# A change to a kernel

A Trainium2 kernel in raw Bass. Each change is traced through the code before it is run; then its result is given, and at the end why.

## The inputs

The reference program's inputs, by name, type and shape:

~~~text
r_dense_x: float32 [512, 128]
ids: int32 [512, 26]
tbl_0: float32 [1250, 128]
tbl_1: float32 [12500, 128]
tbl_2: float32 [1250, 128]
tbl_3: float32 [1000, 128]
tbl_4: float32 [1250, 128]
tbl_5: float32 [1250, 128]
tbl_6: float32 [125000, 128]
tbl_7: float32 [12500, 128]
tbl_8: float32 [1250, 128]
tbl_9: float32 [1000, 128]
tbl_10: float32 [1000, 128]
tbl_11: float32 [1250, 128]
tbl_12: float32 [1000, 128]
tbl_13: float32 [12500, 128]
tbl_14: float32 [12500, 128]
tbl_15: float32 [12500, 128]
tbl_16: float32 [12500, 128]
tbl_17: float32 [1250, 128]
tbl_18: float32 [12500, 128]
tbl_19: float32 [12500, 128]
tbl_20: float32 [1250, 128]
tbl_21: float32 [1250, 128]
tbl_22: float32 [1000, 128]
tbl_23: float32 [1250, 128]
tbl_24: float32 [1250, 128]
tbl_25: float32 [1000, 128]
W_top1: float32 [479, 512]
b_top1: float32 [512]
W_top2: float32 [512, 256]
b_top2: float32 [256]
W_top3: float32 [256, 1]
~~~

## The kernel

This version passes the check below.

~~~python
from contextlib import ExitStack
import concourse.bass as bass
from concourse import mybir
F32 = mybir.dt.float32
F32R = mybir.dt.float32r
I32 = mybir.dt.int32
ALU = mybir.AluOpType
ACT = mybir.ActivationFunctionType
P = 128
TILES = 4
BATCH = TILES * P
FIELDS = 26
SLOTS = FIELDS + 1
D = 128
VOCAB = [1250, 12500, 1250, 1000, 1250, 1250, 125000, 12500, 1250, 1000, 1000, 1250, 1000,
         12500, 12500, 12500, 12500, 1250, 12500, 12500, 1250, 1250, 1000, 1250, 1250, 1000]
LOOK_FIELDS = [3, 9, 10, 12, 22, 25, 0, 2, 4, 5]
GATHER_FIELDS = [f for f in range(FIELDS) if f not in LOOK_FIELDS]
NL = len(LOOK_FIELDS)
NG = len(GATHER_FIELDS)
DENSE = NL
SLOT_FIELDS = LOOK_FIELDS + [FIELDS] + GATHER_FIELDS
CHUNKS = [-(-VOCAB[f] // P) for f in LOOK_FIELDS]
MAX_CHUNKS = max(CHUNKS)
CHUNK_KINDS = sorted(set(CHUNKS))
COUPLES = NL // 2
STEPS = [CHUNKS[2 * j] for j in range(COUPLES)]
STEP0 = [sum(STEPS[:j]) for j in range(COUPLES + 1)]
RING = 7
ACT_COUPLES = [1, 2, 3]
DVE_STEPS = [STEPS[j] - (j in ACT_COUPLES) for j in range(COUPLES)]
DVE_STEP0 = [sum(DVE_STEPS[:j]) for j in range(COUPLES + 1)]
ACT_STEP0 = [STEP0[j] - DVE_STEP0[j] for j in range(COUPLES + 1)]
WIDE_PLACE = [0, 1, 2, 3, 0]
WIDE_OWN = 2
FIRST_COPIED = 8
COPY_CHUNKS = 8
HEAD_STEPS = 4
LEAD_STEPS = 3
assert all(CHUNKS[2 * j] == CHUNKS[2 * j + 1] for j in range(COUPLES))
ARENA = 58
PLACE = [0, 8, 16, 24, 32, 40, 48, 0, 10, 20]
FREED_BY = [None] * 7 + [0, 1, 1]
for _i in range(7, NL):
    _last = max(f for f in range(7) if PLACE[f] < PLACE[_i] + CHUNKS[_i] and PLACE[_i] < PLACE[f] + CHUNKS[f])
    assert FREED_BY[_i] == _last // 2
GROUP = 4
NGROUPS = NG // GROUP
H1 = 512
H2 = 256
N1 = H1 // P
N2 = H2 // P
HALF = N1 // 2
JQ = P // 4
QB = JQ // 2
PACKS = [
    (16, 0, [(1, 0, 11), (0, 1, 16)]),
    (8, 0, [(1, 0, 8), (0, 1, 8)]),
    (4, 0, [(8, 8, 3), (1, 0, 4), (0, 1, 4)]),
    (24, 16, [(1, 0, 3), (0, 1, 8)]),
    (2, 0, [(4, 4, 6), (1, 0, 2), (0, 1, 2)]),
    (1, 0, [(2, 2, 13)]),
    (26, 24, [(0, 1, 2)]),
]
PACK_ENDS = [0, 2, 6]
DOTS = [(16, 11, 1), (4, 12, 3), (1, 3, len(PACKS))]
def pack_order():
    order = []
    for g0, f0, dims in PACKS:
        box = [(f0, g0)]
        for step_g, step_f, count in dims:
            box = [(f + n * step_f, g + n * step_g) for f, g in box for n in range(count)]
        order += box
    return order
PAIRS = SLOTS * (SLOTS - 1) // 2
assert sorted(pack_order()) == [(f, g) for f in range(SLOTS) for g in range(f + 1, SLOTS)]
PAIR_CHUNKS = -(-PAIRS // P)
def pack_count(dims):
    n = 1
    for _, _, count in dims:
        n *= count
    return n
for _c, _end in enumerate(PACK_ENDS):
    assert sum(pack_count(dims) for _, _, dims in PACKS[:_end + 1]) >= min(PAIRS, (_c + 1) * P)
def turn_index(t, g):
    return 1 + t * NGROUPS + g
def build(nc, ids_gather, ids_look, x, tables, looks, w1, b1, w2, b2, w3, out):
    with ExitStack() as ctx:
        def sb(name, shape, dt=F32):
            return ctx.enter_context(nc.sbuf_tensor(name, shape, dt))
        def sem(name):
            return ctx.enter_context(nc.semaphore(name))
        ident = sb("ident", [P, P])
        zeros = sb("zeros", [P, P])
        row_ids = sb("row_ids", [P, len(CHUNK_KINDS), MAX_CHUNKS])
        minus_ids = sb("minus_ids", [P, len(CHUNK_KINDS), MAX_CHUNKS])
        ids_rows = sb("ids_rows", [P, TILES * NG], I32)
        ids_wide = sb("ids_wide", [P, WIDE_OWN, 2 * BATCH], I32)
        with nc.sbuf_tensor("table", [P, ARENA, D], F32) as table:
            pass
        low = sb("low", [P, ARENA, D], F32R)
        high = sb("high", [P, ARENA, D], F32R)
        onehot = sb("onehot", [P, RING, 2 * BATCH], F32R)
        rows = sb("rows", [P, TILES * NG, D])
        x_rows = sb("x_rows", [P, TILES, D])
        dense = sb("dense", [P, BATCH])
        vecs = sb("vecs", [P, BATCH // 2, SLOTS, 2])
        dots = sb("dots", [P, SLOTS, 32])
        pairs = sb("pairs", [P, PAIR_CHUNKS * P])
        pairs_t = sb("pairs_t", [P, PAIR_CHUNKS, P])
        w1_sb = sb("w1_sb", [P, PAIR_CHUNKS + 1, H1])
        w2_sb = sb("w2_sb", [P, N1, H2])
        w3_sb = sb("w3_sb", [P, N2])
        b1_sb = sb("b1_sb", [P, N1])
        b2_sb = sb("b2_sb", [P, N2])
        h1 = sb("h1", [P, N1, P])
        h2 = sb("h2", [P, N2, P])
        y = x_rows[0:1, :, :].rearrange("p t d -> p (t d)")
        turn_ps = ctx.enter_context(nc.psum_tensor("turn_ps", [P, 2, 512], F32))
        gram_ps = ctx.enter_context(nc.psum_tensor("gram_ps", [P, 2, 512], F32))
        look_ps = ctx.enter_context(nc.psum_tensor("look_ps", [P, 4, 512], F32))
        ids_landed = sem("ids_landed")
        wide_landed = [sem(f"wide_landed{j}") for j in range(COUPLES)]
        head_landed = [sem(f"head_landed{i}") for i in range(2)]
        high_head = sem("high_head")
        low_head = sem("low_head")
        table_landed = [sem(f"table_landed{i}") for i in range(NL)]
        x_landed, w1_landed, w2_landed, small_landed = sem("x_landed"), sem("w1_landed"), sem("w2_landed"), sem("small_landed")
        rows_landed = [[sem(f"rows_landed{t}_{g}") for g in range(NGROUPS)] for t in range(TILES)]
        blank = sem("blank")
        consts_ready = sem("consts_ready")
        zeros_ready = sem("zeros_ready")
        high_ready = sem("high_ready")
        high_copied = sem("high_copied")
        low_ready = sem("low_ready")
        hot_ready = sem("hot_ready")
        hot_act = sem("hot_act")
        minus_ready = sem("minus_ready")
        apart_ready = sem("apart_ready")
        step_used = sem("step_used")
        look_saved = sem("look_saved")
        last_look_saved = sem("last_look_saved")
        turned = sem("turned")
        turn_saved = sem("turn_saved")
        gram_done = sem("gram_done")
        dots_ready = sem("dots_ready")
        pairs_packed = sem("pairs_packed")
        pairs_turned = sem("pairs_turned")
        pairs_saved = [sem("pairs_saved_act"), sem("pairs_saved_dve")]
        h1_done = sem("h1_done")
        h1_saved = [sem("h1_saved_dve"), sem("h1_saved_act")]
        h2_done = sem("h2_done")
        h2_saved = [sem("h2_saved_dve"), sem("h2_saved_act")]
        y_done = sem("y_done")
        y_saved = sem("y_saved")
        out_landed = sem("out_landed")
        def part(arena, i):
            return arena[:, PLACE[i]:PLACE[i] + CHUNKS[i], :]
        def copied(i):
            return (gram_ps, turn_ps)[i % 2][:].rearrange("p b (k d) -> p (b k) d", d=D)[:, 0:min(CHUNKS[i], COPY_CHUNKS), :]
        def head(arena, i):
            return part(arena, i)[:, 0:HEAD_STEPS, :]
        def rest(arena, i):
            return part(arena, i)[:, HEAD_STEPS:, :]
        def wide(j):
            place = WIDE_PLACE[j]
            if place < WIDE_OWN:
                return ids_wide[:, place, :]
            first = (TILES - 1) * NG + (place - WIDE_OWN) * (2 * BATCH // D)
            return rows[:, first:first + 2 * BATCH // D, :].rearrange("p n d -> p (n d)").bitcast(I32)
        def kind(j):
            return CHUNK_KINDS.index(STEPS[j])
        def h1_cols(n):
            return look_ps[:, 2 + n // HALF, (n % HALF) * P:(n % HALF + 1) * P]
        def turned_pairs(c):
            return look_ps[:, 1 - c % 2, (2 + c // 2) * P:(3 + c // 2) * P]
        def tile_vecs(t, slots):
            return vecs[:, t * P // 2:(t + 1) * P // 2, slots, :]
        block = ctx.enter_context(nc.Block())
        @block.sync
        def _(sp):
            def wide_dma(j):
                if j == COUPLES - 1:
                    sp.wait_ge(hot_ready, DVE_STEP0[1])
                sp.dma_start(wide(j),
                             ids_look[j * 2 * BATCH:(j + 1) * 2 * BATCH].rearrange("(o n) -> o n", o=1)
                             .to_broadcast([P, 2 * BATCH])).then_inc(wide_landed[j], 16)
            def table_dma(i):
                if FREED_BY[i] is not None:
                    sp.wait_ge(step_used, STEP0[FREED_BY[i] + 1])
                sp.dma_start(part(table, i), looks[i].rearrange("(p k) d -> p k d", p=P)
                             ).then_inc(table_landed[i], 16)
            sp.dma_start(ids_rows[:], ids_gather).then_inc(ids_landed, 16)
            wide_dma(0)
            for i in range(2):
                sp.dma_start(head(table, i), looks[i].rearrange("(p k) d -> p k d", p=P)[:, 0:HEAD_STEPS, :]
                             ).then_inc(head_landed[i], 16)
            for i in range(2):
                sp.dma_start(rest(table, i), looks[i].rearrange("(p k) d -> p k d", p=P)[:, HEAD_STEPS:, :]
                             ).then_inc(table_landed[i], 16)
            wide_dma(1)
            table_dma(2)
            table_dma(3)
            sp.dma_start(x_rows[:], x.rearrange("(t p) d -> p t d", p=P)).then_inc(x_landed, 16)
            table_dma(4)
            wide_dma(2)
            table_dma(5)
            table_dma(6)
            wide_dma(3)
            table_dma(7)
            table_dma(8)
            table_dma(9)
            wide_dma(4)
            sp.dma_start(w1_sb[:].rearrange("p c n -> p (c n)"), w1).then_inc(w1_landed, 16)
            sp.dma_start(b1_sb[:], b1).then_inc(small_landed, 16)
            sp.dma_start(b2_sb[:], b2).then_inc(small_landed, 16)
            sp.dma_start(w3_sb[:], w3).then_inc(small_landed, 16)
            sp.dma_start(w2_sb[:], w2.rearrange("(n p) m -> p n m", p=P)).then_inc(w2_landed, 16)
            sp.wait_ge(y_saved, TILES)
            sp.dma_start(out.rearrange("b o -> o b"), y).then_inc(out_landed, 16)
            sp.wait_ge(out_landed, 16)
        @block.gpsimd
        def _(pool):
            for n, chunks in enumerate(CHUNK_KINDS):
                nc.gpsimd.iota(row_ids[:, n, 0:chunks], pattern=[[1, chunks]], base=0, channel_multiplier=chunks,
                               allow_small_or_imprecise_dtypes=True).then_inc(consts_ready, 1)
            nc.gpsimd.memset(ident[:], 0.0).then_inc(blank, 1)
            pool.wait_ge(blank, 1)
            nc.gpsimd.affine_select(out=ident[:], in_=ident[:], compare_op=ALU.not_equal, fill=1.0, base=0,
                                    pattern=[[-1, P]], channel_multiplier=1).then_inc(consts_ready, 1)
            pool.wait_ge(ids_landed, 16)
            for t in range(TILES):
                if t == TILES - 1:
                    pool.wait_ge(hot_ready, DVE_STEP0[4])
                    pool.wait_ge(hot_act, ACT_STEP0[4])
                for i in range(NG):
                    nc.gpsimd.indirect_dma_start(
                        rows[:, t * NG + i, :], None, tables[GATHER_FIELDS[i]],
                        bass.IndirectOffsetOnAxis(ap=ids_rows[:, t * NG + i:t * NG + i + 1], axis=0)
                    ).then_inc(rows_landed[t][i // GROUP], 16)
        @block.tensor
        def _(pe):
            part_of_code = ExitStack()
            def go_on(name):
                part_of_code.close()
                part_of_code.enter_context(nc.body(name, valid_engines=[mybir.EngineType.PE]))
            def hop(name):
                pe.br(f"{name}_pad")
                go_on(f"{name}_back")
            def pad(name):
                pe.br(f"{name}_over")
                go_on(f"{name}_pad")
                pe.wait_ge(zeros_ready, 1)
                pe.br(f"{name}_back")
                go_on(f"{name}_over")
            def look_up(j):
                if j >= 2:
                    pe.wait_ge(look_saved, j - 1)
                head = HEAD_STEPS if j == 0 else LEAD_STEPS
                order = [(f, name, k) for name in ("high", "low") for f in range(2) for k in range(head)]
                if j > 0:
                    order[:2 * head] = [(f, "high", k) for k in range(head) for f in range(2)]
                order += [(f, name, k) for k in range(head, STEPS[j]) for f in range(2) for name in ("high", "low")]
                for f, name, k in order:
                    i = 2 * j + f
                    if f == 0 and name == "high":
                        if k < DVE_STEPS[j]:
                            pe.wait_ge(hot_ready, DVE_STEP0[j] + k + 1)
                        else:
                            pe.wait_ge(hot_act, ACT_STEP0[j + 1])
                    if j == 0 and k == 0:
                        pe.wait_ge(high_head if name == "high" else low_head, i + 1)
                    if k == (HEAD_STEPS if j == 0 else 0):
                        pe.wait_ge(high_ready if name == "high" else low_ready, i + 1)
                    weights = part(high if name == "high" else low, i)[:, k, :]
                    mm = nc.tensor.matmul(look_ps[:, j % 2 * 2 + f, :], weights,
                                          onehot[:, (STEP0[j] + k) % RING, f * BATCH:(f + 1) * BATCH],
                                          start=(name == "high" and k == 0),
                                          stop=(name == "low" and k == STEPS[j] - 1))
                    if f == 1 and name == "low":
                        mm.then_inc(step_used, 1)
                    if j == COUPLES - 1 and f == 1 and name == "low" and k % 2 == 1 and k < 2 * NGROUPS:
                        turn(0, k // 2)
                    if j == COUPLES - 1 and f == 1 and name == "low" and k == STEPS[j] - 2:
                        hop("tile0")
            def turn_x():
                pe.wait_ge(x_landed, 16)
                for i in range(TILES):
                    mm = nc.tensor.transpose(turn_ps[:, 0, i * P:(i + 1) * P], x_rows[:, i, :], ident[:])
                mm.then_inc(turned, 1)
            def turn(t, g):
                n = turn_index(t, g)
                pe.wait_ge(turn_saved, n - 1)
                pe.wait_ge(rows_landed[t][g], 16 * GROUP)
                for i in range(GROUP):
                    mm = nc.tensor.transpose(turn_ps[:, n % 2, i * P:(i + 1) * P],
                                             rows[:, t * NG + g * GROUP + i, :], ident[:])
                mm.then_inc(turned, 1)
            def gram(t, b, pad_at=None):
                if b == 0:
                    pe.wait_ge(turn_saved, turn_index(t, NGROUPS - 1) + 1)
                    if t > 0:
                        pe.wait_ge(dots_ready, t * len(DOTS))
                for q in range(QB):
                    if q == pad_at:
                        pad(f"gram{t}_{b}")
                    for j in range(4):
                        s = t * P + j * JQ + b * QB + q
                        v = vecs[:, s // 2, :, s % 2]
                        mm = nc.tensor.matmul(gram_ps[32 * j:32 * j + SLOTS, b, q * SLOTS:(q + 1) * SLOTS],
                                              v, v, start=True, stop=True)
                if b == 1:
                    mm.then_inc(gram_done, 1)
            def layer1_dense(t, n0=0, n1=N1):
                if t > 0:
                    pe.wait_ge(h1_saved[0], t * HALF)
                    pe.wait_ge(h1_saved[1], t * HALF)
                for n in range(n0, n1):
                    nc.tensor.matmul(h1_cols(n), w1_sb[:, PAIR_CHUNKS, n * P:(n + 1) * P],
                                     dense[:, t * P:(t + 1) * P], start=(n % HALF == 0), stop=False,
                                     skip_group_check=True)
            def turn_pairs(t, c):
                pe.wait_ge(pairs_packed, t * PAIR_CHUNKS + c + 1)
                if c == 0 and t > 0:
                    pe.wait_ge(h2_saved[1], t)
                if c == 1 and t > 0:
                    pe.wait_ge(y_saved, t)
                if c == 2:
                    pe.wait_ge(pairs_saved[0], t * 2 + 1)
                nc.tensor.transpose(turned_pairs(c), pairs[:, c * P:(c + 1) * P], ident[:]).then_inc(pairs_turned, 1)
            def layer1_pairs(t, c, n0=0, n1=N1):
                if c < 2:
                    pe.wait_ge(pairs_saved[0], t * 2 + c + 1)
                else:
                    pe.wait_ge(pairs_saved[1], t + 1)
                for n in range(n0, n1):
                    mm = nc.tensor.matmul(h1_cols(n), w1_sb[:, c, n * P:(n + 1) * P],
                                          pairs_t[:, c, :], start=False, stop=(c == PAIR_CHUNKS - 1),
                                          skip_group_check=True)
                    if c == PAIR_CHUNKS - 1 and n % HALF == HALF - 1:
                        mm.then_inc(h1_done, 1)
            def layer2(t, m):
                for n in range(N1):
                    if m == 0:
                        pe.wait_ge(h1_saved[n // HALF], t * HALF + n % HALF + 1)
                    mm = nc.tensor.matmul(look_ps[:, m, 0:P], w2_sb[:, n, m * P:(m + 1) * P],
                                          h1[:, n, :], start=(n == 0), stop=(n == N1 - 1))
                mm.then_inc(h2_done, 1)
            def layer2_both(t):
                for n in range(N1):
                    pe.wait_ge(h1_saved[n // HALF], t * HALF + n % HALF + 1)
                    for m in range(N2):
                        mm = nc.tensor.matmul(look_ps[:, m, 0:P], w2_sb[:, n, m * P:(m + 1) * P],
                                              h1[:, n, :], start=(n == 0), stop=(n == N1 - 1))
                        if n == N1 - 1:
                            mm.then_inc(h2_done, 1)
            def layer3(t):
                if t > 0:
                    pe.wait_ge(y_saved, t)
                for m in range(N2):
                    pe.wait_ge(h2_saved[m], t + 1)
                    mm = nc.tensor.matmul(look_ps[0:1, 0, P:2 * P], w3_sb[:, m:m + 1], h2[:, m, :],
                                          start=(m == 0), stop=(m == N2 - 1))
                mm.then_inc(y_done, 1)
            def keep_clock(count):
                for _ in range(count):
                    nc.tensor.matmul(look_ps[:, 2, 0:4 * SLOTS], zeros[:], zeros[:, 0:4 * SLOTS],
                                     start=True, stop=True)
            pe.wait_ge(zeros_ready, 1)
            keep_clock(12)
            pe.wait_ge(wide_landed[0], 16)
            keep_clock(3)
            pe.wait_ge(head_landed[0], 16)
            keep_clock(2)
            look_up(0)
            pe.wait_ge(consts_ready, len(CHUNK_KINDS) + 1)
            turn_x()
            for j in range(1, COUPLES):
                look_up(j)
            turn(1, 0)
            turn(1, 1)
            pe.wait_ge(look_saved, COUPLES)
            pe.wait_ge(last_look_saved, 1)
            gram(0, 0)
            pad("tile0")
            turn(1, 2)
            hop("pairs0")
            gram(0, 1)
            pe.wait_ge(w1_landed, 16)
            layer1_dense(0)
            pad("pairs0")
            turn_pairs(0, 0)
            turn(1, 3)
            turn_pairs(0, 1)
            layer1_pairs(0, 0)
            turn_pairs(0, 2)
            layer1_pairs(0, 1)
            layer1_pairs(0, 2)
            gram(1, 0)
            pe.wait_ge(w2_landed, 16)
            layer2(0, 0)
            layer2(0, 1)
            gram(1, 1)
            turn(2, 0)
            layer1_dense(1)
            layer3(0)
            hop("gram2_0")
            turn_pairs(1, 0)
            turn_pairs(1, 1)
            turn(2, 1)
            layer1_pairs(1, 0)
            turn_pairs(1, 2)
            turn(2, 2)
            layer1_pairs(1, 1)
            layer1_pairs(1, 2)
            turn(2, 3)
            pad("gram2_0")
            layer2(1, 0)
            hop("gram2_1")
            gram(2, 0)
            pad("gram2_1")
            layer2(1, 1)
            gram(2, 1)
            layer1_dense(2)
            turn_pairs(2, 0)
            layer3(1)
            turn(3, 0)
            turn_pairs(2, 1)
            layer1_pairs(2, 0)
            turn_pairs(2, 2)
            layer1_pairs(2, 1)
            hop("gram3_0")
            layer1_pairs(2, 2)
            turn(3, 1)
            layer2(2, 0)
            layer2(2, 1)
            turn(3, 2)
            layer3(2)
            hop("gram3_1")
            turn(3, 3)
            gram(3, 0, pad_at=QB // 2)
            gram(3, 1)
            pad("gram3_1")
            layer1_dense(3, 0, N1 - 1)
            turn_pairs(3, 0)
            layer1_dense(3, N1 - 1, N1)
            layer1_pairs(3, 0, 0, HALF)
            turn_pairs(3, 1)
            layer1_pairs(3, 0, HALF, N1)
            turn_pairs(3, 2)
            layer1_pairs(3, 1)
            layer1_pairs(3, 2)
            layer2_both(3)
            layer3(3)
            pe.br("tensor_end")
            part_of_code.close()
            nc.switch_bb("tensor_end")
        @block.vector
        def _(dve):
            copy = nc.vector.tensor_copy
            def subtract(out, a, b):
                return nc.vector.tensor_tensor(out, a, b, ALU.subtract)
            def make_low(i):
                if i < FIRST_COPIED:
                    dve.wait_ge(high_ready, i + 1)
                    subtract(part(low, i), part(table, i), part(high, i).bitcast(F32)).then_inc(low_ready, 1)
                    return
                dve.wait_ge(high_copied, i - FIRST_COPIED + 1)
                n = min(CHUNKS[i], COPY_CHUNKS)
                ins = subtract(part(low, i)[:, 0:n, :], part(table, i)[:, 0:n, :], copied(i))
                if n < CHUNKS[i]:
                    ins = subtract(part(low, i)[:, n:, :], part(table, i)[:, n:, :], part(high, i)[:, n:, :].bitcast(F32))
                ins.then_inc(low_ready, 1)
            def make_hot(j, k):
                if k == 0:
                    dve.wait_ge(wide_landed[j], 16)
                q = STEP0[j] + k
                if q >= RING:
                    dve.wait_ge(step_used, q - RING + 1)
                nc.vector.tensor_scalar(onehot[:, q % RING, :], wide(j),
                                        row_ids[:, kind(j), k:k + 1], None, ALU.is_equal).then_inc(hot_ready, 1)
            def pack(t):
                dve.wait_ge(gram_done, t + 1)
                done = at = 0
                for piece, (first, count, until) in enumerate(DOTS):
                    products = gram_ps[:, :, 0:QB * SLOTS].rearrange("p h (q g) -> p g h q", g=SLOTS)
                    nc.vector.transpose(dots[:, first:first + count, :], products[:, first:first + count]
                                        ).then_inc(dots_ready, 1)
                    dve.wait_ge(dots_ready, t * len(DOTS) + piece + 1)
                    for m in range(done, until):
                        g, f, dims = PACKS[m]
                        n = pack_count(dims)
                        src = bass.AP(tensor=dots[:].tensor, offset=g * 32 + f,
                                      ap=[[SLOTS * 32, P]] + [[32 * step_g + step_f, count]
                                                              for step_g, step_f, count in dims])
                        names = "abc"[:len(dims)]
                        dst = pairs[:, at:at + n]
                        if len(dims) > 1:
                            dst = dst.rearrange(f"p ({' '.join(names)}) -> p {' '.join(names)}",
                                                **{a: d[2] for a, d in zip(names, dims)})
                        ins = copy(dst, src)
                        if m in PACK_ENDS:
                            ins.then_inc(pairs_packed, 1)
                        at += n
                    done = until
            def save_pairs(t):
                dve.wait_ge(pairs_turned, (t + 1) * PAIR_CHUNKS)
                copy(pairs_t[:, 2, :], turned_pairs(2)).then_inc(pairs_saved[1], 1)
            def save_h1(t):
                dve.wait_ge(h1_done, t * 2 + 1)
                for n in range(HALF):
                    nc.vector.tensor_scalar(h1[:, n, :], h1_cols(n), b1_sb[:, n:n + 1],
                                            0.0, ALU.add, ALU.max).then_inc(h1_saved[0], 1)
            def save_h2(t):
                dve.wait_ge(h2_done, t * 2 + 1)
                nc.vector.tensor_scalar(h2[:, 0, :], look_ps[:, 0, 0:P], b2_sb[:, 0:1], 0.0, ALU.add,
                                        ALU.max).then_inc(h2_saved[0], 1)
            nc.vector.memset(zeros[:], 0.0).then_inc(zeros_ready, 1)
            nc.vector.memset(pairs[:, PAIRS:], 0.0)
            dve.wait_ge(consts_ready, len(CHUNK_KINDS))
            for n, chunks in enumerate(CHUNK_KINDS):
                nc.vector.tensor_scalar(minus_ids[:, n, 0:chunks], row_ids[:, n, 0:chunks], -1.0, None, ALU.mult
                                        ).then_inc(minus_ready, 1)
            for k in range(HEAD_STEPS):
                make_hot(0, k)
            for i in range(2):
                dve.wait_ge(high_head, i + 1)
                subtract(head(low, i), head(table, i), head(high, i).bitcast(F32)).then_inc(low_head, 1)
            make_hot(0, HEAD_STEPS)
            for i in range(2):
                dve.wait_ge(high_ready, i + 1)
                subtract(rest(low, i), rest(table, i), rest(high, i).bitcast(F32)).then_inc(low_ready, 1)
            for k in range(HEAD_STEPS + 1, STEPS[0]):
                make_hot(0, k)
            for j in range(1, COUPLES):
                make_hot(j, 0)
                make_hot(j, 1)
                make_low(2 * j)
                make_hot(j, 2)
                make_low(2 * j + 1)
                for k in range(LEAD_STEPS, DVE_STEPS[j]):
                    make_hot(j, k)
            dve.wait_ge(step_used, STEP0[COUPLES])
            copy(vecs[:, :, NL - 1, :], look_ps[:, (COUPLES - 1) % 2 * 2 + 1, :].rearrange("p (b o) -> p b o", o=2)
                 ).then_inc(last_look_saved, 1)
            dve.wait_ge(small_landed, 48)
            for t in range(TILES):
                pack(t)
                save_pairs(t)
                save_h1(t)
                save_h2(t)
        @block.scalar
        def _(act):
            copy = nc.scalar.copy
            def make_high(i):
                act.wait_ge(table_landed[i], 16)
                copy(part(high, i), part(table, i)).then_inc(high_ready, 1)
            def copy_high(i):
                act.wait_ge(high_ready, i + 1)
                if i - 2 >= FIRST_COPIED:
                    act.wait_ge(low_ready, i - 1)
                if i % 2 == 1:
                    act.wait_ge(turn_saved, 1)
                    act.wait_ge(hot_act, ACT_STEP0[COUPLES])
                n = min(CHUNKS[i], COPY_CHUNKS)
                copy(copied(i), part(high, i)[:, 0:n, :].bitcast(F32)).then_inc(high_copied, 1)
            def make_hot(j):
                k = DVE_STEPS[j]
                q = STEP0[j] + k
                m = ACT_STEP0[j]
                apart = turn_ps[:].rearrange("p b n -> p (b n)")
                if m == 0:
                    act.wait_ge(minus_ready, len(CHUNK_KINDS))
                    act.wait_ge(turn_saved, 1)
                else:
                    act.wait_ge(hot_act, m)
                act.wait_ge(wide_landed[j], 16)
                nc.scalar.activation(apart, wide(j), ACT.Abs,
                                     bias=minus_ids[:, kind(j), k:k + 1]).then_inc(apart_ready, 1)
                act.wait_ge(apart_ready, m + 1)
                act.wait_ge(step_used, q - RING + 1)
                nc.scalar.activation(onehot[:, q % RING, :], apart, ACT.Relu, bias=1.0, scale=-1.0
                                     ).then_inc(hot_act, 1)
            def save_look(j):
                act.wait_ge(step_used, STEP0[j + 1])
                b = j % 2 * 2
                if j < COUPLES - 1:
                    copy(vecs[:, :, 2 * j:2 * j + 2, :], look_ps[:, b:b + 2, :].rearrange("p f (b o) -> p b f o", o=2)
                         ).then_inc(look_saved, 1)
                else:
                    copy(vecs[:, :, 2 * j, :], look_ps[:, b, :].rearrange("p (b o) -> p b o", o=2)).then_inc(look_saved, 1)
            def save_x():
                act.wait_ge(turned, 1)
                copy(dense[:], turn_ps[:, 0, :])
                copy(vecs[:, :, DENSE, :], turn_ps[:, 0, :].rearrange("p (b o) -> p b o", o=2)).then_inc(turn_saved, 1)
            def save_turn(t, g):
                n = turn_index(t, g)
                s = NL + 1 + g * GROUP
                act.wait_ge(turned, n + 1)
                copy(tile_vecs(t, slice(s, s + GROUP)),
                     turn_ps[:, n % 2, :].rearrange("p (s b o) -> p b s o", s=GROUP, o=2)).then_inc(turn_saved, 1)
            def save_pairs(t, c):
                act.wait_ge(pairs_turned, t * PAIR_CHUNKS + c + 1)
                copy(pairs_t[:, c, :], turned_pairs(c)).then_inc(pairs_saved[0], 1)
            def save_h1(t):
                act.wait_ge(h1_done, t * 2 + 2)
                for n in range(HALF, N1):
                    nc.scalar.activation(h1[:, n, :], h1_cols(n), ACT.Relu,
                                         bias=b1_sb[:, n:n + 1]).then_inc(h1_saved[1], 1)
            def save_h2(t):
                act.wait_ge(h2_done, t * 2 + 2)
                nc.scalar.activation(h2[:, 1, :], look_ps[:, 1, 0:P], ACT.Relu,
                                     bias=b2_sb[:, 1:2]).then_inc(h2_saved[1], 1)
            def save_y(t):
                act.wait_ge(y_done, t + 1)
                copy(y[:, t * P:(t + 1) * P], look_ps[0:1, 0, P:2 * P]).then_inc(y_saved, 1)
            act.wait_ge(zeros_ready, 1)
            nc.scalar.activation(h1[0:1, 0, :], zeros[0:1, :], ACT.Relu)
            for i in range(2):
                act.wait_ge(head_landed[i], 16)
                copy(head(high, i), head(table, i)).then_inc(high_head, 1)
            for i in range(2):
                act.wait_ge(table_landed[i], 16)
                copy(rest(high, i), rest(table, i)).then_inc(high_ready, 1)
            make_high(2)
            make_high(3)
            save_look(0)
            save_x()
            make_high(4)
            make_hot(1)
            make_high(5)
            save_look(1)
            make_high(6)
            make_hot(2)
            make_high(7)
            save_look(2)
            make_high(8)
            copy_high(8)
            make_hot(3)
            make_high(9)
            copy_high(9)
            save_look(3)
            save_turn(0, 0)
            save_turn(0, 1)
            save_turn(0, 2)
            save_turn(0, 3)
            save_look(4)
            save_turn(1, 0)
            act.wait_ge(small_landed, 48)
            save_turn(1, 1)
            save_turn(1, 2)
            save_pairs(0, 0)
            save_turn(1, 3)
            save_pairs(0, 1)
            save_h1(0)
            save_h2(0)
            save_turn(2, 0)
            save_y(0)
            save_pairs(1, 0)
            save_pairs(1, 1)
            save_turn(2, 1)
            save_turn(2, 2)
            save_h1(1)
            save_turn(2, 3)
            save_h2(1)
            save_pairs(2, 0)
            save_y(1)
            save_turn(3, 0)
            save_pairs(2, 1)
            save_h1(2)
            save_turn(3, 1)
            save_h2(2)
            save_turn(3, 2)
            save_y(2)
            save_turn(3, 3)
            save_pairs(3, 0)
            save_pairs(3, 1)
            save_h1(3)
            save_h2(3)
            save_y(3)
def kernel(**inputs):
    import numpy as np
    import concourse.bacc as bacc
    from concourse.bass_utils import run_bass_kernel_spmd
    row_of = {}
    for i in range(SLOTS):
        for j in range(i + 1, SLOTS):
            row_of[i, j] = len(row_of)
    order = [row_of[tuple(sorted((SLOT_FIELDS[f], SLOT_FIELDS[g])))] for f, g in pack_order()]
    w1_in = np.asarray(inputs["W_top1"])
    w1 = np.zeros(((PAIR_CHUNKS + 1) * P, H1), w1_in.dtype)
    w1[:PAIRS] = w1_in[np.array(order)]
    w1[PAIR_CHUNKS * P:] = w1_in[PAIRS:]
    ids = np.asarray(inputs["ids"])
    arrays = {
        "ids_gather": ids[:, GATHER_FIELDS].reshape(TILES, P, NG).transpose(1, 0, 2).reshape(P, -1),
        "ids_look": ids[:, LOOK_FIELDS].T.reshape(-1),
        "x": inputs["r_dense_x"],
        "w1": w1.reshape(PAIR_CHUNKS + 1, P, H1).transpose(1, 0, 2).reshape(P, -1),
        "b1": np.asarray(inputs["b_top1"]).reshape(N1, P).T,
        "w2": inputs["W_top2"],
        "b2": np.asarray(inputs["b_top2"]).reshape(N2, P).T,
        "w3": np.asarray(inputs["W_top3"]).reshape(N2, P).T,
    }
    for i, f in enumerate(LOOK_FIELDS):
        rows = np.asarray(inputs[f"tbl_{f}"])
        padded = np.zeros((CHUNKS[i] * P, D), rows.dtype)
        padded[:VOCAB[f]] = rows
        arrays[f"tbl_{f}"] = padded
    for f in GATHER_FIELDS:
        arrays[f"tbl_{f}"] = inputs[f"tbl_{f}"]
    nc = bacc.Bacc("TRN2", target_bir_lowering=False, num_devices=1)
    given, dram = {}, {}
    for name, a in arrays.items():
        given[f"{name}_dram"] = np.ascontiguousarray(a)
        dram[name] = nc.dram_tensor(f"{name}_dram", given[f"{name}_dram"].shape,
                                    mybir.dt.from_np(given[f"{name}_dram"].dtype), kind="ExternalInput").ap()
    out = nc.dram_tensor("out_dram", (BATCH, 1), F32, kind="ExternalOutput").ap()
    build(nc, dram["ids_gather"], dram["ids_look"], dram["x"], {f: dram[f"tbl_{f}"] for f in GATHER_FIELDS},
          [dram[f"tbl_{f}"] for f in LOOK_FIELDS], dram["w1"], dram["b1"], dram["w2"], dram["b2"], dram["w3"], out)
    result = run_bass_kernel_spmd(nc, [given], core_ids=[0])
    return result.results[0]["out_dram"]
~~~

## The check

Each version is built for the chip and then run in the instruction-level simulator with its race detector on. The run must end, and the outputs must be finite and agree with the reference within bounds. A version can fail by a data race, a semaphore race, a deadlock, NaN or inf, wrong values, a read of memory that it has not written, or a refusal by the build. The simulator fills memory that was never written with NaN and refuses most reads of bytes that still belong to an earlier tile.

## Change 1, to the kernel above

~~~diff
--- before.py
+++ after.py
@@ -33,7 +33,7 @@
 ACT_STEP0 = [STEP0[j] - DVE_STEP0[j] for j in range(COUPLES + 1)]
 WIDE_PLACE = [0, 1, 2, 3, 0]
 WIDE_OWN = 2
-FIRST_COPIED = 8
+FIRST_COPIED = 6
 COPY_CHUNKS = 8
 HEAD_STEPS = 4
 LEAD_STEPS = 3
@@ -561,7 +561,7 @@
                     act.wait_ge(low_ready, i - 1)
                 if i % 2 == 1:
                     act.wait_ge(turn_saved, 1)
-                    act.wait_ge(hot_act, ACT_STEP0[COUPLES])
+                    act.wait_ge(hot_act, ACT_STEP0[i // 2])
                 n = min(CHUNKS[i], COPY_CHUNKS)
                 copy(copied(i), part(high, i)[:, 0:n, :].bitcast(F32)).then_inc(high_copied, 1)
             def make_hot(j):
@@ -574,6 +574,8 @@
                     act.wait_ge(turn_saved, 1)
                 else:
                     act.wait_ge(hot_act, m)
+                if 2 * j > FIRST_COPIED:
+                    pass
                 act.wait_ge(wide_landed[j], 16)
                 nc.scalar.activation(apart, wide(j), ACT.Abs,
                                      bias=minus_ids[:, kind(j), k:k + 1]).then_inc(apart_ready, 1)
@@ -631,8 +633,10 @@
             make_high(5)
             save_look(1)
             make_high(6)
+            copy_high(6)
             make_hot(2)
             make_high(7)
+            copy_high(7)
             save_look(2)
             make_high(8)
             copy_high(8)
~~~

### Trace

1. The hunks, in order.
 - `FIRST_COPIED = 6`: `make_low(6)` and `make_low(7)` take the PSUM-copy branch, and the counts on `high_copied` shift.
 - `copy_high`: the odd-i wait on `hot_act` becomes `ACT_STEP0[i // 2]`; it guards `turn_ps`.
 - `make_hot` on the scalar queue: `if 2 * j > FIRST_COPIED: pass`.
 - Scalar sequence: `copy_high(6)` after `make_high(6)`, and `copy_high(7)` after `make_high(7)`.

2. Constants. `CHUNKS` is 8 for i = 0..5 and 10 for i = 6..9. `STEPS = [8,8,8,10,10]`, `STEP0 = [0,8,16,24,34,44]`, `DVE_STEPS = [8,7,7,9,10]`, `ACT_STEP0 = [0,0,1,2,3,3]`. `copied(i)` is `gram_ps` for even i and `turn_ps` for odd i: 8 chunks × 128 fp32 = 1024 columns, both banks of the tensor.

3. Do the counts agree? `make_low(i)` waits for `high_copied` at i − 5: 1, 2, 3, 4 for i = 6..9. The scalar queue increments it in the order 6, 7, 8, 9, so each value names its copy. The tail chunks 8..9 read `part(high, i)`, which `copy_high` has already waited for through `high_ready`. Counts close.

4. Legality. The subtract has `copied(i)` as its only PSUM input and writes SBUF; the Trainium skill's PSUM page allows VectorE one PSUM tensor input. The scalar copy writes fp32 to PSUM. Both legal.

5. `gram_ps` reuse. `copy_high(8)` overwrites what `copy_high(6)` left. As 8 − 2 ≥ 6, it runs `act.wait_ge(low_ready, i - 1)`, value 7. Heads increment `low_head`, so `low_ready` is one per table and 7 means low 0..6 are finished. `make_low(6)` has read `gram_ps`; PE's `gram(0, 0)` comes much later. Closed by that wait.

6. `turn_ps` before `copy_high(7)`. Its earlier user is `apart` in `make_hot(2)`, whose Relu increments `hot_act` to 2. `copy_high(7)` waits for `ACT_STEP0[3]` = 2, and for `turn_saved` 1 after the x copy. Closed. For i = 9 the wait is `ACT_STEP0[4]` = 3, after `make_hot(3)`'s Relu, plus `low_ready` 8. That pair is also closed.

7. `turn_ps` after `copy_high(7)`. The scalar order is `copy_high(7)`, `save_look(2)`, `make_high(8)`, `copy_high(8)`, `make_hot(3)`. `make_hot(3)` has m = 2, and its first activation writes `apart`, all of `turn_ps`. Does anything order that write after DVE's read of `copied(7)`?
 - `act.wait_ge(hot_act, m)`: value 2, the scalar engine's own Relu.
 - The added `if 2 * j > FIRST_COPIED`: 6 > 6 is false, and its body is `pass`.
 - `act.wait_ge(wide_landed[j], 16)`: a DMA.
 - From the preceding `copy_high(8)`: `low_ready` ≥ 7, which covers `make_low(6)` but not `make_low(7)`, the eighth increment.
 - `act.wait_ge(step_used, q - RING + 1)`, value 27: placed after the `apart` write, so too late.

8. Does DVE order supply the missing edge? In couple 3 it runs `make_hot(3,0)`, `make_hot(3,1)`, `make_low(6)`, `make_hot(3,2)`, `make_low(7)`. The increment to `low_ready` 7 comes from `make_low(6)`; one one-hot step still precedes `make_low(7)`. `make_hot(3,2)` has q = 26 and waits for `step_used` 20, a PE event independent of the scalar engine's next step. After `low_ready` 7 the scalar engine does one copy and then writes `apart`, while DVE does one compare and then reads `turn_ps`. Neither waits for the other. This is an unordered write against a read of both banks. The PSUM page also says that ScalarE and VectorE in one bank × quadrant together collide.

9. Does PE close it indirectly? The only earlier PE event the scalar queue has waited for is `save_look(2)`'s `step_used` 24, the end of couple 2. That needs low 4 and 5, not low 7. No path.

10. Deadlock. `copy_high(8)` needs low 6, which needs `high_copied` 1 and `step_used` 19 from couple 2. Couple 2 needs `look_saved` 1 and `hot_act` 2, both produced earlier on the scalar queue. `make_low(7)` needs `high_copied` 2, also earlier. `make_hot(3)`'s 27 needs low 7 and `look_saved` 2, neither of which waits for it. No cycle closes.

11. PE's `turn(0, 0)` writes `turn_ps` in couple 4 only after the k = 0 low weights waited for `low_ready` 10, so all `copied` reads are over. Closed.

12. Forecast. The one fault is step 7: `make_hot(3)` overwrites `turn_ps` with no wait for `make_low(7)`. The missing edge exists on every schedule, so the race detector should report it; wrong low parts of table 7 would be only a possible consequence.

Verdict before the run: it fails with a data race (chance of passing: 4 in 100).

### Result

The version failed with a data race.

~~~text
PsumBankConflict: PSUM bank conflict (core 0): Activation WRITE(turn_ps) and the earlier DVE READ(turn_ps) both use PSUM bank 0, partitions 0-31, and nothing orders them: the earlier instruction is DVE instruction #40 and engine Activation is only synchronized with DVE instructions through #38.
Prior Instruction I-1466 : DVE TensorTensor wait:S[high_copied]>=2 out=[dt.float32r@low_set:[[7424, 128], [1, 1024]]] in=[dt.float32@table_set:[[7424, 128], [1, 1024]], dt.float32@turn_ps_set:[[1024, 128], [1, 1024]]] op=AluOpType.subtract 
Current Instruction I-1653 : ACT Activation wait:S[wide_landed3]>=16 out=[dt.float32@turn_ps_set:[[1024, 128], [1, 1024]]] in=[dt.int32@rows_set+7168:[[8192, 128], [1, 1024]], dt.float32@minus_ids_set+19:[[20, 128], [1, 1]], 1, 0] func=ActivationFunctionType.Abs  update:S[apart_ready]++1
~~~

## Trying a fix

Step 7 found this: Activation I-1653 is `make_hot(3)`'s Abs into `turn_ps`; I-1466 is `make_low(7)`'s read, DVE #40, beyond synchronized #38. The test `2 * j > FIRST_COPIED` should include 6 and wait for `low_ready` 8. Before the Abs is the narrowest place; `copy_high(9)` already waits for 8.

~~~diff
--- before.py
+++ after.py
@@ -575,6 +575,6 @@
                 else:
                     act.wait_ge(hot_act, m)
-                if 2 * j > FIRST_COPIED:
-                    pass
+                if 2 * j >= FIRST_COPIED:
+                    act.wait_ge(low_ready, 2 * j + 2)
                 act.wait_ge(wide_landed[j], 16)
                 nc.scalar.activation(apart, wide(j), ACT.Abs,
~~~

For `j` = 3 the wait is `low_ready` 8, the increment on `make_low(7)`'s tail subtract, after its `turn_ps` read. The new risk is a deadlock: `make_low(7)` needs `high_copied` 2 and, through `make_hot(3, 2)`, `step_used` 20, both reachable without the blocked activation, which makes step 33. Couples 1 and 2 skip the wait. A second fault hidden behind the first is possible, but the other PSUM handovers trace as closed. Chance of passing: 93 in 100.

The patched version passed the check.

The passing run confirms that the patch cures the conflict without deadlock; the patched version was not run on a chip. Both copies into PSUM that the change added are kept. What is given up is the overlap of `make_hot(3)`'s Abs with `make_low(7)`, including its tail subtract, which does not read `turn_ps`. The code shows no other place to mend: `copy_high(9)`'s wait for `low_ready` 8 is now already met there.

## Why change 1 failed

The message and the Trainium skill's PSUM page give the rule: two engines' accesses to one bank × quadrant must be ordered. By that page an overlap on a chip raises `PSUM_COLLISION` and mostly gives the reader wrong data; whether the two overlap on a chip was not tried. An Abs that finished before the read would not overlap it, but would leave `make_low(7)` to subtract the Abs result.

In the passing kernel table 7 was below `FIRST_COPIED`, so its subtract read `high` in SBUF, and `copy_high(9)` came after the last Relu.

The trace in hindsight. The forecast of a data race was right, and steps 7 and 8 decided it.

Step 9 is false in "The only earlier PE event the scalar queue has waited for is `save_look(2)`'s `step_used` 24". The queue had also waited for `step_used` 8 and 16 in `save_look`, 9 and 17 in `make_hot(1)` and `make_hot(2)`, and `turned` 1 in `save_x`. The value 24 is the latest, and none of them follows `make_low(7)`, so the finding stands.

The failing run answers the question of step 7, and the patched version's pass agrees with step 12 that this was the one fault the check would report.

To carry over. When a scratch PSUM tensor gains an earlier use, list every later access of another engine to the same banks and check that some chain of waits puts it after the new use itself, not merely after the increment before it.
